# A change to a kernel

A Trainium2 kernel in raw Bass. Each change is traced through the code before it is run; then its result is given, and at the end why.

## The inputs

The reference program's inputs, by name, type and shape:

~~~text
x: float32 [3125, 128]
src: int32 [100000]
dst: int32 [100000]
edge_weight: float32 [100000]
L0_gnn_W1: float32 [3, 128, 128]
L0_gnn_b1: float32 [3, 128]
L0_gnn_W2: float32 [3, 128, 128]
L0_gnn_b2: float32 [3, 128]
L0_gnn_gamma: float32 [3, 128]
L0_gnn_beta: float32 [3, 128]
L1_gnn_W_in: float32 [128, 32]
L1_gnn_b_in: float32 [32]
L1_gnn_Wl0: float32 [32, 128]
L1_gnn_bl0: float32 [128]
L1_gnn_Wr0: float32 [32, 128]
L1_gnn_br0: float32 [128]
L1_gnn_att0: float32 [4, 32]
L1_gnn_bo0: float32 [128]
L1_gnn_g0: float32 [128]
L1_gnn_be0: float32 [128]
L1_gnn_Wl1: float32 [128, 128]
L1_gnn_bl1: float32 [128]
L1_gnn_Wr1: float32 [128, 128]
L1_gnn_br1: float32 [128]
L1_gnn_att1: float32 [4, 32]
L1_gnn_bo1: float32 [128]
L1_gnn_g1: float32 [128]
L1_gnn_be1: float32 [128]
L1_gnn_Wl2: float32 [128, 128]
L1_gnn_bl2: float32 [128]
L1_gnn_Wr2: float32 [128, 128]
L1_gnn_br2: float32 [128]
L1_gnn_att2: float32 [4, 32]
L1_gnn_bo2: float32 [128]
L1_gnn_g2: float32 [128]
L1_gnn_be2: float32 [128]
L1_gnn_W_out: float32 [128, 128]
L1_gnn_b_out: float32 [128]
L2_gnn_hyperedge_weight: float32 [625]
L2_gnn_W: float32 [128, 128]
L2_gnn_b: float32 [128]
L3_gnn_mW1: float32 [257, 128]
L3_gnn_mb1: float32 [128]
L3_gnn_mW2: float32 [128, 128]
L3_gnn_mb2: float32 [128]
L3_gnn_uW1: float32 [256, 128]
L3_gnn_ub1: float32 [128]
L3_gnn_ln_g: float32 [128]
L3_gnn_ln_b: float32 [128]
L3_gnn_uW2: float32 [128, 128]
L3_gnn_ub2: float32 [128]
~~~

## The kernel

This version passes the check below. Parts that the changes do not touch are left out, as marked.

~~~python
from contextlib import ExitStack
from itertools import count
import concourse.bass as bass
from concourse import mybir
F32 = mybir.dt.float32
BF16 = mybir.dt.bfloat16
F16 = mybir.dt.float16
I32 = mybir.dt.int32
ALU = mybir.AluOpType
ACT = mybir.ActivationFunctionType
AX_X = mybir.AxisListType.X
N = 3125
E = 100000
D = 128
HYPER = 625
HEADS, HID = 4, 32
P = 125
WIN = N // P
TILES = E // P
RROWS = 100
TPR = TILES // RROWS
HALF = 4
QUADS = TILES // HALF
RING = 20
STAGES = RING // HALF
HELD = 18
TEAMS = QUADS + WIN - 1
BLOCKS = 14
BSTEPS = TEAMS // BLOCKS
BT = BSTEPS * HALF
SIDE_BLOCKS = BLOCKS // 2
GROUP = BSTEPS // 4
# ... lines 33 to 35 left out
STEPS = TEAMS * HALF
PAIR = 2 * HALF
LOOPS = TEAMS // 2
AHEAD = 4
PAD = STEPS + AHEAD * HALF
ACCW = D + 2 * HEADS + 1
ROW = D + HEADS
BIG = 1.0e30
ROUND = 12582912.0
EPS = 1e-5
PICK = 4
PER = 4
# ... lines 48 to 58 stand in the diff
assert RING % PICK == 0 and FIRST <= GROUP and IDLE in (0, 1) and E // RROWS == 2 * HALF * P and FIRST + PER * LAST == PICKS and LAST < BLOCKS - 1
GROUPS = (WIN + 3) // 4
CHUNK = 261
SIDE = 2 * CHUNK
FIELDS = 6
COLS = FIELDS * SIDE
UNIT = 16
FIVE = 5
assert QUADS % RING == 0 and RING % HALF == 0 and TILES % HALF == 0
assert TEAMS == BLOCKS * BSTEPS and BSTEPS % AHEAD == 0 and GROUP * AHEAD == BSTEPS and BT <= 128
assert TEAMS % AHEAD == 0 and COLS >= N and UNIT ** FIELDS <= 2 ** 24 and WIN % FIVE == 0
assert STEPS % PAIR == 0 and WIN * P == N and TILES * P == E
class Link:
    def __init__(self, eng, sem):
        self.eng, self.sem, self.n = eng, sem, 0
# ... lines 74 to 77 left out
def each(ap, n):
    return ap.unsqueeze(2).broadcast_to([ap.shape[0], ap.shape[1], n])
def rows_of(ap, n):
    return ap.unsqueeze(1).broadcast_to([ap.shape[0], n, ap.shape[1]])
# ... lines 82 to 85 left out
class Scope:
# ... lines 87 to 99 left out
    def sb(self, name, shape, dt=F32):
        return self.ctx.enter_context(self.nc.sbuf_tensor(f"{name}_{self.stage}", shape, dt))
    def ps(self, name, shape, dt=F32):
        return self.ctx.enter_context(self.nc.psum_tensor(f"{name}_{self.stage}", shape, dt))
    def sem(self, name):
        self.used.append(self.nc.alloc_semaphore(f"{name}_{self.stage}"))
        return self.used[-1]
    def sems(self, name):
        return [self.sem(f"{name}{p}") for p in range(2)]
    def block(self):
        return self.ctx.enter_context(self.nc.Block())
PIECES = ((0, 112), (112, P))
def wide(eng, dst, src, sem):
    for lo, hi in PIECES:
        eng.dma_start(dst[lo:hi], src[lo:hi]).then_inc(sem, 16)
def load(nc, pairs):
    with Scope(nc) as sc:
# ... lines 117 to 119 left out
        def _(sp):
            for dst, src in pairs:
                sp.dma_start(dst, src, allow_slow_non_contiguous=dst.shape[0] * dst.shape[-1] < 1000).then_inc(loaded, 16)
            sp.wait_ge(loaded, 16 * len(pairs))
# ... lines 124 to 205 left out
def normalize(nc, y, eps, before=None, gain=None, shift=None, func=None, after=None, store=None):
    with Scope(nc) as sc:
# ... lines 208 to 213 left out
        stored = sc.sem("stored")
        block = sc.block()
        if store is not None:
            @block.sync
            def _(sp):
# ... lines 219 to 221 left out
                sp.wait_ge(stored, 16 * len(PIECES) * (WIN // FIVE))
# ... lines 223 to 316 left out
        for sem in pair:
            eng.sem_inc(sem, 1)
def before(i, unit=1):
# ... lines 320 to 322 left out
def landed(i, dmas=1):
    return 16 * dmas * (i + 1)
# ... lines 325 to 328 left out
    for sem in freed:
# ... lines 330 to 339 left out
def windows_of(nc, eng, g, k, n=AHEAD):
    return nc.values_load_multi_w_load_instructions(g.team_win[0:1, bass.ds(k + 1, n)], engines=(eng.engine,), min_val=0, max_val=WIN - 1,
                                                    skip_runtime_bounds_check_because="prepare counts them up from 0, one for each later window")[1]
# ... lines 343 to 353 left out
    for sem, count in values_ready:
# ... lines 355 to 361 left out
def neighbour_sums(nc, g, table, y):
    width = D + 1
    with Scope(nc) as sc:
# ... lines 365 to 371 left out
        fetched, staged, rows_in, made, summed, added = (sc.sems(x) for x in ("fetched", "staged", "rows_in", "made", "summed", "added"))
# ... lines 373 to 407 left out
def begin(eng, *sems):
    for sem in sems:
        eng.sem_inc(sem, AHEAD)
def after(k, lag=0):
    return k - lag + 1 + AHEAD
def gather_quads(pool, table, rows, now, held_up, staged, kept, rows_in, picks=()):
# ... lines 414 to 422 left out
def pass_quads(sp, g, now, staged, rows_in, here, kept, step_done, held, picks, lead, fetch, fetched, fetching):
    def stage(n, group):
        sp.dma_start(now[:, n, :], g.tile_src[:, bass.ds(HALF * HALF * group, HALF * HALF)]).then_inc(staged[n], 16)
    def free(quad):
        last = sp.value_load(g.quad_done[0:1, bass.ds(quad, 1)], min_val=1 + AHEAD, max_val=TEAMS + AHEAD)
        sp.wait_ge(step_done, last)
        sp.sem_inc(kept, 1)
    def quads(i):
        for q in range(RING):
# ... lines 432 to 435 left out
            if q in picks:
                hold(sp, rows_in[q], landed(i, HALF - 1), fetching)
                sp.wait_ge(fetched[picks.index(q)], landed(i, len(PIECES)))
# ... lines 439 to 468 left out
    def __init__(self, eng, sem, base=0):
        self.eng, self.sem, self.base, self.n = eng, sem, base, 0
# ... lines 471 to 478 left out
def attention(nc, g, table, xl, xr, ft, att, own_att, own_logit):
    SOFT = 37
    with Scope(nc) as sc:
# ... lines 482 to 495 left out
        nodes = sc.sb("nodes", [P, WIN])
        srcs = sc.sb("srcs", [P, GROUP * P], F16)
        hot_n = ft[0:P, :].rearrange("p (w e) -> p w e", e=P)
# ... lines 499 to 519 left out
        late = sums[:, 1, 256:256 + ROW]
        wide_srcs = turn[0:P, 0, 0:GROUP * P]
        held_up_too = sc.sem("held_up_too")
        srcs_in, laid, noded, mixed, evicted, stored, fetching, returned = (sc.sem(x) for x in ("srcs_in", "laid", "noded", "mixed", "evicted", "stored", "fetching", "returned"))
# ... lines 524 to 526 left out
        held_up, warm, own_ready, step, soft, here, kept, spread, reduced, scaled, summed = (sc.sem(x) for x in names)
# ... lines 528 to 537 left out
        def _(sp):
# ... lines 539 to 543 left out
            sp.wait_ge(mixed, len(CUTS) * (PICKS + 1))
# ... lines 545 to 547 left out
        def _(act):
            begin(act, made, tailed)
            act.copy(warmed[:, :], g.eps[0:P, :]).then_inc(warm, 1)
# ... lines 551 to 556 left out
            def widen(c, m, i, q):
                act.wait_ge(hot_in[q], landed(m))
                act.wait_ge(closed, after(c, 2))
                act.copy(hot32[:, q % 2, :], hot[:, q, :]).then_inc(made, 1)
                act.copy(values[:, q % 2, :, D:ACCW], tail[:, bass.ds(HALF * AHEAD * i + HALF * q, HALF), :]).then_inc(tailed, 1)
            flat_srcs = g.picked_src.rearrange("t e -> (t e)")
            def load_srcs(t, n=PER):
                act.dma_start(srcs[:, 0:n * P], flat_srcs[bass.ds(t * P, n * P)].partition_broadcast(P)).then_inc(srcs_in, 16)
            def lay(m, n=PER):
                act.wait_ge(srcs_in, landed(m))
                act.copy(wide_srcs[:, 0:n * P], srcs[:, 0:n * P]).then_inc(laid, 1)
            def store_picked(t, bank=mixture):
                act.wait_ge(mixed, len(CUTS) * (t + 2))
                if not (isinstance(t, int) and t == 0):
                    act.wait_ge(stored, landed(t - 1, len(PIECES)))
                act.copy(picked, bank).then_inc(evicted, 1)
                act.wait_ge(evicted, t + 1)
                wide(act, store[bass.ds(t, 1), :, :].rearrange("a p f -> (a p) f"), picked, stored)
# ... lines 575 to 586 left out
            act.wait_ge(laid, 1)
# ... lines 588 to 591 left out
            act.wait_ge(laid, 2)
# ... lines 593 to 612 left out
            def lay_next(b):
                lay(b + 1)
                act.wait_ge(laid, b + 2)
# ... lines 616 to 633 left out
            last = TEAMS - BSTEPS
# ... lines 635 to 643 left out
            for q in range(2):
                act.wait_ge(hot_t_in[q], landed(TEAMS // AHEAD))
            act.wait_ge(stored, landed(PICKS - 1, len(PIECES)))
            act.wait_ge(srcs_in, landed(LAST + 1))
        @block.tensor
        def _(pe):
            begin(pe, spread, closed)
            pe.sem_inc(mixed, len(CUTS))
            def spread_rows(k, m, q, source):
                p = q % 2
                quad, at, w = source
                own = [parts[:, part, bass.ds(w, 1), :].rearrange("p w f -> p (w f)") for part in range(3)]
                pe.wait_ge(hot_t_in[q], landed(m))
                pe.wait_ge(summed, after(k, 2))
                for j in range(HALF):
                    for part in range(3):
                        pe.matmul(zp[:, p, j, 0:ROW], hot_t[:, q, j * P:(j + 1) * P], own[part], start=part == 0 and j % 2 == 0, stop=False, skip_group_check=True)
                hold(pe, here, (quad & 255) + 1, held_up_too)
                for half in range(2):
                    ins = pe.matmul(zp[:, p, 2 * half:2 * half + 2, 0:ROW], g.ident[0:P, 0:P], rows[:, bass.ds(at, 1), 2 * half:2 * half + 2, :].rearrange("p a j f -> p (a j) f"),
                                    start=False, stop=True, skip_group_check=True)
                ins.then_inc(spread, 1)
# ... lines 666 to 674 left out
            def pick(t, r, bank=mixture):
                pe.wait_ge(noded, len(CUTS) * t + r + 1)
                if r == 0 and not (isinstance(t, int) and t == 0):
                    pe.wait_ge(evicted, t)
                for w in range(*CUTS[r]):
                    ins = pe.matmul(bank, hot_n[:, w, :], xr[:, w, :], start=w == 0, stop=w == WIN - 1)
                ins.then_inc(mixed, 1)
# ... lines 682 to 758 left out
        def _(dve):
            begin(dve, scaled, reduced, summed, weighted, accd)
            def point(t, i, r):
                lo, hi = CUTS[r]
                dve.wait_ge(mixed, len(CUTS) * t + r + 1)
                src = wide_srcs.rearrange("p (t e) -> p t e", e=P)[:, bass.ds(i, 1), :].broadcast_to([P, hi - lo, P])
                dve.tensor_tensor(hot_n[:, lo:hi, :], src, each(nodes[:, lo:hi], P), ALU.is_equal).then_inc(noded, 1)
# ... lines 766 to 768 left out
            dve.wait_ge(laid, 1)
# ... lines 770 to 804 left out
            def weigh(c, i, q, at):
                dve.wait_ge(closed, after(c, 2))
                dve.tensor_tensor(values[:, q % 2, :, 0:D].rearrange("p j (h c) -> p j h c", h=HEADS),
                                  rows[:, bass.ds(at, 1), :, 0:D].rearrange("p a j (h c) -> p (a j) h c", h=HEADS),
                                  tail[:, bass.ds(HALF * AHEAD * i + HALF * q, HALF), 0:HEADS].unsqueeze(3).broadcast_to([P, HALF, HEADS, HID]), ALU.mult).then_inc(weighted, 1)
# ... lines 810 to 814 left out
            def softmax(b):
# ... lines 816 to 852 left out
                first = g.first[:, bass.ds(BT * b, BT)]
# ... lines 854 to 872 left out
            dve.wait_ge(laid, 2)
# ... lines 874 to 877 left out
            def both(b, i, picking):
                first = isinstance(i, int) and i == 0
                for q in range(AHEAD):
                    k = BSTEPS * b + AHEAD * i + q
                    c = k - BSTEPS
                    if picking:
                        choose(b, i, q)
                    for stage, _ in enumerate(logits(k, i, q)):
                        if stage == 0:
                            if q == 0:
                                pairs = step_pairs(nc, dve, g, c)
                            weigh(c, i, q, pairs[q][0])
                        elif q > 1 or not first:
                            add_team(c - 2, (q - 2) % AHEAD, pairs[q][1])
            def rest_of(b, picking):
                with dve.Fori(1, GROUP) as i:
                    both(b, i, picking)
                ws = windows_of(nc, dve, g, BSTEPS * b - 2, 2)
                for q in range(2):
                    add_team(BSTEPS * b - 2 + q, q + 2, ws[q])
                softmax(b)
            with dve.Fori(1, LAST) as b:
                if IDLE == 0:
                    dve.wait_ge(laid, b + 2)
                both(b, 0, IDLE == 0)
                if IDLE:
                    dve.wait_ge(laid, b + 2)
                rest_of(b, True)
            with dve.Fori(LAST, BLOCKS) as b:
                both(b, 0, False)
                rest_of(b, False)
            last = TEAMS - BSTEPS
            def close(i):
                pairs = step_pairs(nc, dve, g, last + AHEAD * i)
                for q in range(AHEAD):
                    c = last + AHEAD * i + q
                    weigh(c, i, q, pairs[q][0])
                    if q > 1 or not isinstance(i, int):
                        add_team(c - 2, (q - 2) % AHEAD, pairs[q][1])
            close(0)
            with dve.Fori(1, GROUP) as i:
                close(i)
            ws = windows_of(nc, dve, g, TEAMS - 2, 2)
            for q in range(2):
                add_team(TEAMS - 2 + q, q + 2, ws[q])
def message_sums(nc, g, table, at, pa, pb):
# ... lines 924 to 930 stand in the diff
        hot = sc.sb("hot", [P, AHEAD, HALF * P], BF16)
        hot_t = sc.sb("hot_t", [P + 3, AHEAD, HALF * P], BF16)
        onehot = sc.sb("onehot", [P, AHEAD, HALF, P])
        own_parts = sc.sb("own_parts", [P + 3, 3, WIN, D], BF16)
# ... lines 935 to 942 stand in the diff
        z, values, picked = (flat[:, e - n:e] for n, e in zip(places, ends_at))
        z = z.rearrange("p (a j f) -> p a j f", a=2, f=D)
        values = values.rearrange("p (a j f) -> p a j f", a=2, f=width)
        picked = picked.rearrange("p (a f) -> p a f", a=2)
# ... lines 947 to 957 stand in the diff
        staged = [sc.sem(f"staged{n}") for n in range(STAGES)]
        hot_in, hot_t_in, ew_in = ([sc.sem(f"{x}{q}") for q in range(AHEAD)] for x in ("hot_in", "hot_t_in", "ew_in"))
        block = sc.block()
        batches = TEAMS // steps
        @block.gpsimd
        def _(pool):
            gather_quads(pool, table, rows, now, held_up, staged, kept, rows_in, OFTEN)
        @block.sync
        def _(sp):
            def fetch(i, q):
                n = OFTEN.index(q)
                sp.wait_ge(stored[n % 2], before(len(OFTEN) // 2 * i + n // 2 + 1, 16 * len(PIECES)))
                wide(sp, rows[:, q, HALF - 1, :], g.more_rows[bass.ds(len(OFTEN) * i + n, 1), :, :].rearrange("a p f -> (a p) f"), fetched[n])
            pass_quads(sp, g, now, staged, rows_in, here, kept, added, HALF, OFTEN, 1, fetch, fetched, fetching)
        @block.scalar
        def _(act):
            begin(act, made, active)
            prime(act, stored)
# ... lines 976 to 982 left out
            def widen(k, m, q):
                act.wait_ge(hot_in[q], landed(m))
                act.wait_ge(summed, after(k, AHEAD))
                for j in range(HALF):
                    ins = act.activation(onehot[:, q, j, :], hot[:, q, j * P:(j + 1) * P], ACT.Identity, scale=g.ew[:, bass.ds(HALF * k + j, 1)])
                ins.then_inc(made, 1)
            def apply(k, p):
                act.wait_ge(added, after(k))
# ... lines 991 to 1055 stand in the diff
            pe.sem_inc(mixed, 2)
            def spread_rows(k, m, q, w):
                p = q % 2
                pe.wait_ge(hot_t_in[q], landed(m))
                pe.wait_ge(ew_in[q], landed(m))
                pe.wait_ge(added, after(k, 2))
                for j in range(HALF):
                    for part in range(3):
                        ins = pe.matmul(zp[:, p, j, :], hot_t[:, q, j * P:(j + 1) * P], own_parts[:, part, bass.ds(w, 1), :].rearrange("p w f -> p (w f)"),
                                        start=part == 0 and j == 0, stop=part == 2, skip_group_check=True)
                ins.then_inc(spread, 1)
            def pick(t, p, r):
                lo, hi = halves[r]
                pe.wait_ge(noded, 2 * t + r + 1)
                if r == 0:
                    pe.wait_ge(evicted, t + 1)
                for w in range(lo, hi):
                    ins = pe.matmul(mixture[:, p, 0:3 * D], hot_n[:, w, :], row_parts[:, w, :, :].rearrange("p k f -> p (k f)"), start=w == 0, stop=w == WIN - 1)
                ins.then_inc(mixed, 1)
            def sum_team(k, q):
                pe.wait_ge(made, after(k))
                pe.wait_ge(active, after(k))
                pe.wait_ge(accd, after(k, 2))
# ... lines 1079 to 1093 stand in the diff
            for t in range(SET):
                for r in range(2):
# ... lines 1096 to 1107 stand in the diff
            begin(dve, added, accd)
            dve.sem_inc(evicted, 2)
            link = Link(dve, step)
            link(dve.tensor_scalar(nodes[:, :], g.iota[0:P, 0:WIN], float(P), g.lane[:, :], ALU.mult, ALU.add))
            link(dve.tensor_scalar(nodes[:, :], nodes[:, :], float(-(N // 2)), None, ALU.add))
            for w in range(0, WIN, FIVE):
                rest = pa[:, w:w + FIVE, :]
                for k in range(3):
                    link(dve.tensor_copy(row_parts[:, w:w + FIVE, k, :], rest))
                    if k < 2:
# ... lines 1118 to 1135 stand in the diff
                    link(dve.tensor_copy(own_parts[:, k, w:w + FIVE, :], rest))
                    if k < 2:
                        link(dve.tensor_tensor(left[:, :, :], rest, own_parts[:, k, w:w + FIVE, :], ALU.subtract))
                    rest = left[:, :, :]
# ... lines 1140 to 1151 stand in the diff
                row = g.acc[:, bass.ds(w, 1), 0:width]
                dve.tensor_tensor(row, row, sums[:, p:p + 1, 0:width], ALU.add).then_inc(accd, 1)
            def add_rows(k, p, quad, slot):
                dve.wait_ge(here, (quad & 255) + 1)
# ... lines 1156 to 1191 stand in the diff
    for k, n in chunks:
        at = slice(512 * k, 512 * k + n)
        if plus is None:
            ins = dve.tensor_copy(out[:, at], bank[:, k, 0:n])
        else:
            ins = dve.tensor_tensor(out[:, at], bank[:, k, 0:n], plus[:, at], ALU.add)
        if taken is not None:
            ins.then_inc(taken, 1)
def scatter_to_sources(nc, g, table, y, out, plus, first=None):
    wide = N + 1
    chunks = [(k, min(512, N - 512 * k)) for k in range((N + 511) // 512)]
    with Scope(nc) as sc:
# ... lines 1204 to 1208 left out
        nodes = sc.sb("nodes", [P, wide], F16)
        hot = sc.sb("hot", [P, 2, wide], BF16)
        zero = sc.sb("zero", [P, 512], BF16)
        bank = sc.ps("bank", [128, len(chunks), 512])
        cleared, finished, noded = sc.sem("cleared"), sc.sem("finished"), sc.sem("noded")
        taken, flat_ready = sc.sem("taken"), sc.sem("flat_ready")
        flat = sc.ps("flat", [P, 512])
        tabled = sc.sem("tabled")
        fetched, staged, rows_in, hot_made, hot_used = (sc.sems(x) for x in ("fetched", "staged", "rows_in", "hot_made", "hot_used"))
        cut = [sc.sems(f"cut{k}") for k in range(3)]
        left = [sc.sems(f"left{k}") for k in range(2)]
# ... lines 1220 to 1226 left out
        def _(pool):
            with pool.If(many_pairs(pool, g)):
                prime(pool, fetched, staged)
                pool.iota(nodes[:, :], pattern=[[1, wide]], base=-(N // 2), channel_multiplier=0,
                          allow_small_or_imprecise_dtypes=True).then_inc(noded, 1)
                pool.wait_ge(tabled, 16)
                with pool.Fori(0, LOOPS) as i:
# ... lines 1234 to 1236 left out
        def _(dve):
            with dve.If(many_pairs(dve, g)):
                prime(dve, hot_made, *cut, *left)
                dve.memset(zero[:, :], 0.0).then_inc(cleared, 1)
                dve.wait_ge(noded, 1)
                with dve.Fori(0, LOOPS) as i:
                    for p in range(2):
                        row = rows[:, p, :, :]
                        dve.wait_ge(rows_in[p], landed(i, HALF))
# ... lines 1246 to 1253 left out
                        for j in range(HALF):
                            b, use = j % 2, HALF * i + 2 * p + j // 2
                            dve.wait_ge(hot_used[b], use + 3)
                            dve.tensor_scalar(hot[:, b, :], nodes[:, :], g.src_key[:, bass.ds(PAIR * i + HALF * p + j, 1)], None,
                                              ALU.is_equal).then_inc(hot_made[b], 1)
# ... lines 1259 to 1291 left out
def count_pairs(nc, g, counts, loads):
    EIGHT, LEAD = 2 * AHEAD, AHEAD
    ROUNDS = TEAMS // EIGHT
    with Scope(nc) as sc:
        nodes = sc.sb("nodes", [P, SIDE], F16)
# ... lines 1297 to 1306 left out
        noded, drawn, cleared, hot_made, loaded, hot_t_made, turned, placed, held_up, held_up_too = (sc.sem(x) for x in names)
        hot_used, copied, slots_in = (sc.sems(x) for x in ("hot_used", "copied", "slots_in"))
# ... lines 1309 to 1311 left out
        kept = lambda i: before(i, 16 * len(PIECES))
        turned_by = lambda k, lag=0: k - lag + 1 + EIGHT
        @block.sync
        def _(sp):
            for dst, src in loads:
                sp.dma_start(dst, src, allow_slow_non_contiguous=dst.shape[0] * dst.shape[-1] < 1000).then_inc(loaded, 16)
# ... lines 1318 to 1336 left out
            for n in range(EIGHT // 2):
                sp.wait_ge(hot_t_kept[n], kept(ROUNDS))
                sp.wait_ge(hot_kept[n], kept(ROUNDS))
            sp.wait_ge(loaded, 16 * len(loads))
        @block.gpsimd
        def _(pool):
            def load_slots(i, h):
                pool.dma_start(spread_slots[:, AHEAD * h:AHEAD * (h + 1), :].rearrange("p a n -> p (a n)"),
                               flat_slots[bass.ds(HALF * P * (EIGHT * i + AHEAD * h), AHEAD * HALF * P)].partition_broadcast(P)).then_inc(slots_in[h], 16)
            for h in range(2):
                load_slots(0, h)
            pool.iota(nodes[:, :], pattern=[[1, SIDE]], base=0, channel_multiplier=0,
                      allow_small_or_imprecise_dtypes=True).then_inc(noded, 1)
# ... lines 1350 to 1354 left out
        def _(dve):
# ... lines 1356 to 1358 left out
            dve.wait_ge(noded, 1)
            def make_hot_t(i, p):
                i, p = i + p // EIGHT, p % EIGHT
                if p % AHEAD == 0:
                    dve.wait_ge(slots_in[p // AHEAD], landed(i))
                if p % 2 == 0:
                    dve.wait_ge(hot_t_kept[p // 2], kept(i))
                dve.wait_ge(turned, turned_by(EIGHT * i + p, EIGHT))
                dve.tensor_scalar(hot_t[:, p, :], spread_slots[:, p, :], g.lane[:, :], None, ALU.is_equal).then_inc(hot_t_made, 1)
            def make_hot(i, p):
                k = EIGHT * i + p
                dve.wait_ge(hot_used[1], after(k, AHEAD))
                for j in range(HALF):
                    s = bass.ds(HALF * k + j, 1)
                    dve.tensor_scalar(hot[:, p % AHEAD, j, :], nodes[:, :], g.src_lo[:, s], g.src_unit[:, s],
                                      ALU.is_equal, ALU.mult).then_inc(hot_made, 1)
# ... lines 1375 to 1424 left out
        def _(act):
# ... lines 1426 to 1428 left out
            def place(i, p):
                i, p = i + p // EIGHT, p % EIGHT
                k = EIGHT * i + p
                if p % 2 == 0:
                    act.wait_ge(hot_kept[p // 2], kept(i))
                act.wait_ge(hot_used[1], after(k, AHEAD))
                act.wait_ge(turned, turned_by(k))
                act.copy(hot_dst[:, p, :].rearrange("p (j n) -> p j n", n=P), back[:, p % AHEAD, 0:HALF, 0:P]).then_inc(placed, 1)
# ... lines 1437 to 1443 left out
            with act.Fori(0, ROUNDS - 1) as i:
                for p in range(EIGHT):
                    if p == 0:
                        ws = windows_of(nc, act, g, EIGHT * i, EIGHT)
                    place(i, p + 1)
                    keep_counts(EIGHT * i + p, ws[p])
            for p in range(EIGHT):
                if p == 0:
                    ws = windows_of(nc, act, g, TEAMS - EIGHT, EIGHT)
# ... lines 1453 to 1455 left out
def sums_from_counts(nc, g, pairs, counts, weight, x, out, plus):
    low = HYPER // P
    chunks = [(k, min(512, N - 512 * k)) for k in range((N + 511) // 512)]
    RISE, KEEP, KINDS = 6, 6, 5
    TOP = FIELDS - 1
    with Scope(nc) as sc:
# ... lines 1462 to 1480 left out
        stored = [sc.sem(f"stored{r}") for r in range(KEEP)]
# ... lines 1482 to 1487 left out
        def _(sp):
            sp.dma_start(hw[:, 0:low, :], weight.rearrange("(w p a) -> p w a", p=P, a=1), allow_slow_non_contiguous=True).then_inc(hw_in, 16)
            sp.dma_start(hw[:, low, :], weight[HYPER - 1:HYPER].partition_broadcast(P), allow_slow_non_contiguous=True).then_inc(hw_in, 16)
# ... lines 1491 to 1493 left out
            for r in range(KEEP):
                sp.wait_ge(stored[r], 16 * len(PIECES) * len(range(r, WIN, KEEP)))
# ... lines 1496 to 1553 left out
        def _(act):
            act.wait_ge(biased, 1)
            for t in range(WIN + TOP - 1):
                for w, f in in_hand(t):
                    if f == TOP and w >= KEEP:
                        act.wait_ge(stored[w % KEEP], 16 * len(PIECES) * (w // KEEP))
# ... lines 1560 to 1583 left out
def cut_rows(dve, link, y, rest, parts, cut, count=WIN):
# ... lines 1585 to 1592 left out
def sums_to_sources(nc, g, table, pairs, y, out, plus=None, count=WIN, meanwhile=None):
# ... lines 1594 to 1636 left out
def sums_to_hyperedges(nc, g, table, pairs, y):
    low = HYPER // P
    with Scope(nc) as sc:
# ... lines 1640 to 1650 left out
        at = lambda w: sums[:, w // 4, (w % 4) * D:(w % 4 + 1) * D]
# ... lines 1652 to 1668 left out
        def _(pe):
# ... lines 1670 to 1689 left out
            pe.matmul(at(4), zero[:, 0:P], zero[:, 0:D], start=False, stop=True, skip_group_check=True).then_inc(finished, 1)
        @block.scalar
        def _(act):
            prime(act, copied)
            with act.Fori(0, WIN // FIVE) as i:
                for b in range(FIVE):
                    act.wait_ge(turned[b], i + 1)
                    act.wait_ge(used[b], before(i))
                    act.copy(counts_t[:, b, :].rearrange("p (w n) -> p w n", n=P), turn[:, b, 0:low, 0:P]).then_inc(copied[b], 1)
# ... lines 1699 to 1701 left out
def prepare(nc, g, sc, src, dst, edge_weight, x, nodes):
# ... lines 1703 to 1708 left out
    g.first = sc.sb("first", [P, PAD])
# ... lines 1710 to 1717 left out
    steps = sc.sb("steps", [P, TEAMS + 2], I32)
# ... lines 1719 to 1725 left out
    g.picked_src = nc.dram_tensor("picked_src", (PICKS + PER, P), F16, kind="Internal").ap()
    g.more_src = nc.dram_tensor("more_src", (MORE, P), F16, kind="Internal").ap()
# ... lines 1728 to 1730 left out
    with Scope(nc) as s1:
# ... lines 1732 to 1740 left out
        ones = s1.sb("ones", [RROWS, P])
        thousand = s1.sb("thousand", [RROWS, 1])
        previous = s1.sb("previous", [RROWS, 1])
        bounds = s1.sb("bounds", [RROWS, LATER])
        below, reached, border = (s1.sb(k, [RROWS, LATER]) for k in ("below", "reached", "border"))
# ... lines 1746 to 1750 left out
        team_past, quad_past = s1.sb("team_past", [LATER, TEAMS], BF16), s1.sb("quad_past", [LATER, QUADS], BF16)
        ones16 = s1.sb("ones16", [LATER, P], BF16)
        eight = s1.sb("eight", [P, 1])
        pick = s1.sb("pick", [RROWS, TPR, STEPS], BF16)
# ... lines 1755 to 1761 left out
        tile_src = s1.sb("tile_src", [P, TILES + RING * HALF], I32)
        quad = s1.sb("quad", [P, TEAMS])
        slot = s1.sb("slot_", [P, TEAMS])
        over = s1.sb("over", [P, QUADS])
        slot_rows = s1.sb("slot_rows", [SIXTY, FIFTEEN, P], F16)
        src16 = s1.sb("src16", [RROWS, 2, P], F16)
        with Scope(nc) as s2:
            names = ("dst_in", "pre_in", "src_in", "ew_in", "pre_set", "zeroed", "drawn", "step", "bordered", "totalled", "compared", "summed")
            dst_in, pre_in, src_in, ew_in, pre_set, zeroed, drawn, step, bordered, totalled, compared, summed = (s2.sem(k) for k in names)
            names = ("sourced", "src_cut", "dst_parted", "src_parted", "ew_cut", "ew_left", "natural", "tiled", "picks", "picked", "kept", "x_in", "slotted", "rows_turned", "rows_kept", "tabled", "halved")
            sourced, src_cut, dst_parted, src_parted, ew_cut, ew_left, natural, tiled, picks, picked, kept, x_in, slotted, rows_turned, rows_kept, tabled, halved = (s2.sem(k) for k in names)
            bank = s2.ps("bank", [P, 8, 512])
            border_rows = bank[0:LATER, 4:6, 0:rlen // 2]
            has_border, rows_below = bank[0:LATER, 0, 0:1], bank[0:LATER, 0, 1:2]
            teams_past, quads_past = bank[:, 1, 0:TEAMS], bank[:, 1, 256:256 + QUADS]
# ... lines 1777 to 1779 left out
            def _(sp):
                sp.dma_start(dst_i[:, :], dst.rearrange("(r l) -> r l", l=rlen)).then_inc(dst_in, 16)
                sp.dma_start(pre_i[1:RROWS, :], dst[rlen - 1:E - 1].rearrange("(r l) -> r l", l=rlen)).then_inc(pre_in, 16)
                sp.dma_start(pre_i[0:1, 1:rlen], dst[0:rlen - 1].rearrange("(r l) -> r l", r=1)).then_inc(pre_in, 16)
                sp.dma_start(src_i[:, :], src.rearrange("(r l) -> r l", l=rlen)).then_inc(src_in, 16)
                sp.dma_start(ew_row[:, :], edge_weight.rearrange("(r l) -> r l", l=rlen)).then_inc(ew_in, 16)
                wide(sp, x[:, :, :], by_window(nodes), x_in)
# ... lines 1787 to 1799 stand in the diff
                pool.memset(pre_i[0:1, 0:1], -1).then_inc(pre_set, 1)
                pool.memset(g.ident[:, :], 0.0).then_inc(zeroed, 1)
                for out, pattern, base, by in ((bounds, [[P, LATER]], P, 0), (bound, [[0, 1]], P, P), (later, [[0, 1]], 1, 1), (teams, [[1, TEAMS]], 0, 0),
                                               (eight, [[0, 1]], 0, TPR), (tile, [[1, STEPS]], 0, 0), (g.iota, [[1, P]], 0, 0), (g.lane, [[0, 1]], 0, 1)):
                    pool.iota(out[:, :], pattern=pattern, base=base, channel_multiplier=by,
# ... lines 1805 to 1809 left out
            def _(act):
                act.wait_ge(sourced, 1)
                act.copy(src_parts[0][:, :], src_row[:, :]).then_inc(src_cut, 1)
                act.wait_ge(ew_in, 16)
                act.copy(ew_parts[0][:, :], ew_row[:, :]).then_inc(ew_cut, 1)
                for k in range(1, 3):
                    act.wait_ge(ew_left, k)
                    act.copy(ew_parts[k][:, :], ew_rest[k - 1][:, :]).then_inc(ew_cut, 1)
                for m in range(0, FIFTEEN, 4):
                    n = min(4, FIFTEEN - m)
                    act.wait_ge(rows_turned, m // 8 + 1)
                    act.copy(slot_rows[:, m:m + n, :], bank[0:SIXTY, m // 4 % 2, 0:n * P].rearrange("p (m l) -> p m l", l=P)).then_inc(rows_kept, 1)
# ... lines 1822 to 1825 left out
            def _(dve):
# ... lines 1827 to 1832 left out
                for t, v in ((g.slot, -1.0), (g.first, 0.0), (g.ew, 0.0), (g.key, -1.0), (g.src_lo, -2000.0), (g.src_unit, 1.0), (g.src_key, -9000.0)):
# ... lines 1834 to 1842 left out
                last = dst_row[:, rlen - 1:rlen]
                link(dve.tensor_scalar(below[:, :], bounds[:, :], last, None, ALU.is_gt))
# ... lines 1845 to 1876 left out
                for b8 in range(TPR):
                    dve.tensor_scalar(pick[:, b8, :], tile[0:RROWS, :], float(b8), None, ALU.is_equal).then_inc(picks, 1)
# ... lines 1879 to 1921 left out
                lo, key, field = g.src_lo[:, 0:STEPS], g.src_key[:, 0:STEPS], got[:, :]
# ... lines 1923 to 1973 left out
def prepare_runs(nc, g, sc):
# ... lines 1975 to 1981 left out
    with Scope(nc) as s1:
# ... lines 1983 to 1987 left out
        step, turned, taken, cols_ready, cols_turned, kept = (s1.sem(x) for x in ("step", "turned", "taken", "cols_ready", "cols_turned", "kept"))
        block = s1.block()
        @block.sync
        def _(sp):
# ... lines 1992 to 1994 left out
            sp.wait_ge(kept, 16 * len(PIECES) * (TURNED - TEAMS))
# ... lines 1996 to 2040 left out
def layer0(nc, g, a, x, table, pairs):
    with Scope(nc) as sc:
# ... lines 2043 to 2047 left out
        loads = [(w1[:, :, :], a["L0_gnn_W1"].rearrange("l i o -> i l o")), (w2[:, :, :], a["L0_gnn_W2"].rearrange("l i o -> i l o"))]
# ... lines 2049 to 2088 left out
def attention_rows(nc, g, i, k, ft, w, att_w, bias, late, own, table, xr, xl, loads):
    per = 3
    groups = [range(v, min(v + per, WIN)) for v in range(0, WIN, per)]
    with Scope(nc) as sc:
        mixed = sc.sb("mixed", [D, D])
# ... lines 2094 to 2097 left out
        def _(sp):
            sp.dma_start(g.features, ft[:, :]).then_inc(moved, 16)
            for dst, src in loads:
                sp.dma_start(dst, src, allow_slow_non_contiguous=True).then_inc(loaded, 16)
# ... lines 2102 to 2105 left out
            sp.wait_ge(loaded, 16 * len(loads))
# ... lines 2107 to 2138 left out
def layer1(nc, g, a, x, table):
# ... lines 2140 to 2145 left out
    with Scope(nc) as sc:
# ... lines 2147 to 2153 left out
        late = sc.sb("late", [P, D])
# ... lines 2155 to 2232 left out
def layer2(nc, g, a, x, table, pairs):
    low = HYPER // P
    with Scope(nc) as sc:
# ... lines 2236 to 2243 left out
        last = sc.sb("last", [P, P])
# ... lines 2245 to 2255 left out
        scatter_to_sources(nc, g, table, he, ft, None, first=(g.weight[:, :], g.beyond[:, :]))
# ... lines 2257 to 2285 left out
        with Scope(nc) as s1:
            turned = s1.sb("turned", [128, P])
            across = s1.ps("across", [128, 2, 512])
            spread, taken, mixed = (s1.sem(k) for k in ("spread", "taken", "mixed"))
# ... lines 2290 to 2306 left out
        sums_to_sources(nc, g, table, pairs, he, ft, count=low, meanwhile=far_edges)
# ... lines 2308 to 2313 left out
def layer3(nc, g, a, x, table, out):
    with Scope(nc) as sc:
        at = sc.sb("at", [128, N])
# ... lines 2317 to 2381 left out
def layer3_rows(nc, g, ft, m1, u1, m2, mb1, ub1, mb2, pa, pb, own, joint, each_edge, table):
    with Scope(nc) as sc:
# ... lines 2384 to 2386 left out
        summed, taken, stored, moved, step, joined, spread, ready = (sc.sem(x) for x in ("summed", "taken", "stored", "moved", "step", "joined", "spread", "ready"))
# ... lines 2388 to 2428 left out
def program(nc, a, out, upto=4):
# ... lines 2430 to 2435 left out
    pairs = nc.dram_tensor("pairs", (WIN, P, COLS), BF16, kind="Internal").ap()
# ... lines 2437 to 2469 left out
~~~

## The check

Each version is built for the chip and then run in the instruction-level simulator with its race detector on. The run must end, and the outputs must be finite and agree with the reference within bounds. A version can fail by a data race, a semaphore race, a deadlock, NaN or inf, wrong values, a read of memory that it has not written, or a refusal by the build. The simulator fills memory that was never written with NaN and refuses most reads of bytes that still belong to an earlier tile.

## Change 1, to the kernel above

~~~diff
--- before.py
+++ after.py
@@ -48,11 +48,13 @@
 FIRST = 2
 PICKS = QUADS // PICK
 PICKED = tuple(range(PICK - 1, RING, PICK))
-EVERY = 2
-MORE = QUADS // EVERY
-OFTEN = tuple(range(EVERY - 1, RING, EVERY))
-SET = AHEAD
+TURN = 10
+CHOSEN = (1, 2, 4, 5, 7, 8, 9)
+OFTEN = tuple(q for q in range(RING) if q % TURN in CHOSEN)
+MORE = len(OFTEN) * (QUADS // RING)
+SET = 5
 SETS = MORE // SET
+HALVES = ((0,), (1,), (2,), (3, 4), (5,), (6,), (7,), (8, 9))
 CUTS = ((0, 9), (9, 17), (17, WIN))
 LAST = (PICKS - FIRST) // PER
 IDLE = GROUP - PER
@@ -924,7 +926,7 @@
     width = D + 1
     halves = ((0, 13), (13, WIN))
     steps = 2 * AHEAD
-    assert MORE == SET * SETS and SETS < TEAMS // steps - 2 and len(OFTEN) % 2 == 0 and 3 * D <= 512 and SET * P <= 512 and N <= 2 * (N - FIVE * D)
+    assert MORE == SET * SETS and SETS == TEAMS // steps and SETS % 2 == 0 and len(OFTEN) % 2 == 0 and 3 * D <= 512 and N + 2 * SET * P < 2 * (N - FIVE * D)
     with Scope(nc) as sc:
         rows = sc.sb("rows", [P, RING, HALF, D])
         now = sc.sb("now", [P, STAGES, HALF * HALF], I32)
@@ -935,8 +937,8 @@
         row_parts = sc.sb("row_parts", [P, WIN, 3, D], BF16)
         left = at[:, N - FIVE * D:N].rearrange("p (w f) -> p w f", f=D)
         nodes = sc.sb("nodes", [P, WIN])
-        srcs = sc.sb("srcs", [P, SET * P], F16)
         hot_n = at.bitcast(BF16)[0:P, 0:WIN * P].rearrange("p (w e) -> p w e", e=P)
+        srcs = at.bitcast(F16)[0:P, N + 1:N + 1 + 2 * SET * P].rearrange("p (a t e) -> p a t e", a=2, e=P)
         flat = pb[0:P, :, :].rearrange("p w f -> p (w f)")
         places = (2 * HALF * D, 2 * HALF * width, 2 * D)
         ends_at = [sum(places[:n + 1]) for n in range(len(places))]
@@ -947,11 +949,11 @@
         zp = sc.ps("zp", [P, 2, HALF, D])
         sums = sc.ps("sums", [P, 2, 512])
         mixture = sc.ps("mixture", [P, 2, 512])
-        spread_srcs = sc.ps("spread_srcs", [P, 512])
+        spread_nodes = sc.ps("spread_nodes", [P, 512])
         kept, here = sc.sem("kept"), sc.sem("here")
         names = ("held_up", "step", "own_ready", "rows_ready", "made", "spread", "added", "active", "summed", "accd")
         held_up, step, own_ready, rows_ready, made, spread, added, active, summed, accd = (sc.sem(x) for x in names)
-        srcs_in, laid, noded, mixed, evicted, fetching = (sc.sem(x) for x in ("srcs_in", "laid", "noded", "mixed", "evicted", "fetching"))
+        srcs_in, noded, mixed, evicted, fetching = (sc.sem(x) for x in ("srcs_in", "noded", "mixed", "evicted", "fetching"))
         stored = sc.sems("stored")
         fetched = [sc.sem(f"fetched{n}") for n in range(len(OFTEN))]
         rows_in = [sc.sem(f"rows_in{q}") for q in range(RING)]
@@ -991,65 +993,57 @@
                 act.wait_ge(summed, after(k, 2))
                 act.activation(values[:, p, :, 0:D], z[:, p, :, :], ACT.Silu).then_inc(active, 1)
             flat_srcs = g.more_src.rearrange("t e -> (t e)")
-            def load_srcs(s):
-                act.dma_start(srcs[:, :], flat_srcs[bass.ds(SET * P * s, SET * P)].partition_broadcast(P)).then_inc(srcs_in, 16)
-            def lay(s):
-                act.wait_ge(srcs_in, landed(s))
-                if not (isinstance(s, int) and s == 0):
-                    act.wait_ge(noded, 2 * SET * s)
-                act.copy(spread_srcs[:, 0:SET * P], srcs[:, :]).then_inc(laid, 1)
-            def load_next(s):
-                act.wait_ge(laid, s)
-                load_srcs(s)
+            def load_srcs(s, p):
+                if not (isinstance(s, int) and s < 2):
+                    act.wait_ge(noded, 2 * SET * (s - 1))
+                act.dma_start(srcs[:, p, :, :].rearrange("p t e -> p (t e)"), flat_srcs[bass.ds(SET * P * s, SET * P)].partition_broadcast(P)).then_inc(srcs_in, 16)
             def store_picked(t, p):
                 act.wait_ge(evicted, t + 1 + 2)
                 wide(act, g.more_rows[bass.ds(t, 1), :, :].rearrange("a p f -> (a p) f"), picked[:, p, :], stored[p])
             def four_quads(k):
                 return step_quads(nc, act, g, k)[0]
-            def batch(b, storing=True, laying=True, loading=True, late=None, last=False):
-                for i in range(2):
-                    first = steps * b + AHEAD * i
-                    if not (last and i == 1):
+            def batch(i, odd, loading=True, storing=True, last=False):
+                b, s = 2 * i + odd, 2 * i + odd + 1
+                for h in range(2):
+                    first = steps * b + AHEAD * h
+                    if not (last and h == 1):
                         quads = four_quads(first + AHEAD - 1)
                     for q in range(AHEAD):
-                        k, e = first + q, AHEAD * i + q
+                        k, e = first + q, AHEAD * h + q
                         apply(k, q % 2)
                         if not (last and e >= steps - 3):
                             load_spread(k + 3, (q + 3) % AHEAD, quads[q])
                         if not (last and e >= steps - 2):
-                            widen(k + 2, 2 * b + i + (q + 2) // AHEAD, (q + 2) % AHEAD)
+                            widen(k + 2, 2 * b + h + (q + 2) // AHEAD, (q + 2) % AHEAD)
                         if not (last and e >= steps - AHEAD):
                             load_hot(k + AHEAD, q)
-                        if storing and e % 2:
-                            store_picked(SET * (b + 1) + e // 2 - 1, (e // 2 + 1) % 2)
-                        if late is not None and e == 1:
-                            store_picked(late, late % 2)
-                        if laying and e == steps - 2:
-                            lay(b + 2)
-                        if laying and loading and e == steps - 1:
-                            load_next(b + 3)
-            load_srcs(0)
+                        if e < 2:
+                            store_picked(SET * (s - 1) + e + 3, (odd + e + 1) % 2)
+                        if storing and e in (3, 5, 6):
+                            j = (3, 5, 6).index(e)
+                            store_picked(SET * s + j, (odd + 1 + j) % 2)
+                        if loading and e == steps - 1:
+                            load_srcs(s + 2, 1 - odd)
+            for s in range(2):
+                load_srcs(s, s)
             for q in range(AHEAD):
                 load_hot(q, q)
             quads = four_quads(0)
             for q in range(3):
                 load_spread(q, q, quads[q])
-            lay(0)
-            load_next(1)
             for q in range(2):
                 widen(q, 0, q)
-            lay(1)
-            load_next(2)
-            for t in range(SET - 1):
+            load_srcs(2, 0)
+            for t in range(3):
                 store_picked(t, t % 2)
-            with act.Fori(0, SETS - 3) as b:
-                batch(b)
-            batch(SETS - 3, loading=False)
-            batch(SETS - 2, laying=False)
-            batch(SETS - 1, storing=False, laying=False, late=MORE - 1)
-            with act.Fori(SETS, batches - 1) as b:
-                batch(b, storing=False, laying=False)
-            batch(batches - 1, storing=False, laying=False, last=True)
+            pairs = batches // 2
+            with act.Fori(0, pairs - 2) as i:
+                for odd in range(2):
+                    batch(i, odd)
+            batch(pairs - 2, 0)
+            batch(pairs - 2, 1, loading=False)
+            batch(pairs - 1, 0, loading=False)
+            batch(pairs - 1, 1, loading=False, storing=False, last=True)
         @block.tensor
         def _(pe):
             begin(pe, spread, summed)
@@ -1079,15 +1073,16 @@
                 for j in range(HALF):
                     ins = pe.matmul(sums[:, q % 2, 0:width], onehot[:, q, j, :], values[:, q % 2, j, :], start=j == 0, stop=j == HALF - 1)
                 ins.then_inc(summed, 1)
-            def batch(b, first=False, picking=True, last=False):
-                for i in range(2):
-                    ws = windows_of(nc, pe, g, steps * b + AHEAD * i + 1)
+            def batch(i, odd, first=False, picking=True, last=False):
+                b = 2 * i + odd
+                for h in range(2):
+                    ws = windows_of(nc, pe, g, steps * b + AHEAD * h + 1)
                     for q in range(AHEAD):
-                        k, e = steps * b + AHEAD * i + q, AHEAD * i + q
+                        k, e = steps * b + AHEAD * h + q, AHEAD * h + q
                         if not (last and e == steps - 1):
-                            spread_rows(k + 1, 2 * b + i + (q + 1) // AHEAD, (q + 1) % AHEAD, ws[q])
-                        if picking:
-                            pick(SET * (b + 1) + e // 2, e // 2 % 2, e % 2)
+                            spread_rows(k + 1, 2 * b + h + (q + 1) // AHEAD, (q + 1) % AHEAD, ws[q])
+                        for n in HALVES[e] if picking else ():
+                            pick(SET * (b + 1) + n // 2, (odd + 1 + n // 2) % 2, n % 2)
                         if not (first and e == 0):
                             sum_team(k - 1, (q - 1) % AHEAD)
             pe.wait_ge(rows_ready, 1)
@@ -1096,12 +1091,14 @@
                     pick(t, t % 2, r)
             pe.wait_ge(own_ready, 1)
             spread_rows(0, 0, 0, windows_of(nc, pe, g, 0, 2)[0])
-            batch(0, first=True)
-            with pe.Fori(1, SETS - 1) as b:
-                batch(b)
-            with pe.Fori(SETS - 1, batches - 1) as b:
-                batch(b, picking=False)
-            batch(batches - 1, picking=False, last=True)
+            batch(0, 0, first=True)
+            batch(0, 1)
+            pairs = batches // 2
+            with pe.Fori(1, pairs - 1) as i:
+                for odd in range(2):
+                    batch(i, odd)
+            batch(pairs - 1, 0)
+            batch(pairs - 1, 1, picking=False, last=True)
             sum_team(TEAMS - 1, AHEAD - 1)
         @block.vector
         def _(dve):
@@ -1118,18 +1115,21 @@
                         link(dve.tensor_tensor(left[0:P, :, :], rest, row_parts[:, w:w + FIVE, k, :], ALU.subtract))
                     rest = left[0:P, :, :]
             dve.sem_inc(rows_ready, 1)
-            def point(t, j, r):
+            def point(s, odd, n):
+                j, r = n // 2, n % 2
                 lo, hi = halves[r]
-                dve.wait_ge(mixed, 2 * t + r + 1)
-                src = spread_srcs[:, j * P:(j + 1) * P].unsqueeze(1).broadcast_to([P, hi - lo, P])
-                dve.tensor_tensor(hot_n[:, lo:hi, :], src, each(nodes[:, lo:hi], P), ALU.is_equal).then_inc(noded, 1)
+                if n == 0:
+                    dve.wait_ge(srcs_in, landed(s))
+                dve.wait_ge(mixed, 2 * SET * s + n + 1)
+                src = srcs[:, odd, j:j + 1, :].broadcast_to([P, hi - lo, P])
+                dve.tensor_tensor(hot_n[:, lo:hi, :], src, each(spread_nodes[:, lo:hi], P), ALU.is_equal).then_inc(noded, 1)
             def evict(t, m, p):
                 dve.wait_ge(mixed, 2 * t + 4)
                 dve.wait_ge(stored[p], before(m, 16 * len(PIECES)))
                 dve.tensor_reduce(picked[:, p, :], mixture[:, p, 0:3 * D].rearrange("p (k f) -> p f k", k=3), AX_X, ALU.add).then_inc(evicted, 1)
-            dve.wait_ge(laid, 1)
-            for r in range(2):
-                point(0, 0, r)
+            link(dve.tensor_copy(spread_nodes[:, 0:WIN], nodes[:, :]))
+            for n in range(2):
+                point(0, 0, n)
             for w in range(0, WIN, FIVE):
                 rest = pb[:, w:w + FIVE, :]
                 for k in range(3):
@@ -1140,12 +1140,11 @@
             link(dve.memset(values[:, :, :, D:width], 1.0))
             link(dve.memset(g.acc[:, :, :], 0.0))
             dve.sem_inc(own_ready, 1)
-            for t in range(1, SET):
-                for r in range(2):
-                    point(t, t, r)
-                evict(t - 1, (t - 1) // 2, (t - 1) % 2)
-            dve.wait_ge(laid, 2)
-            point(SET, 0, 0)
+            for n in range(2, 2 * SET):
+                point(0, 0, n)
+                if n % 2:
+                    evict(n // 2 - 1, (n // 2 - 1) // 2, (n // 2 - 1) % 2)
+            point(1, 1, 0)
             def add_team(k, p, w):
                 dve.wait_ge(summed, after(k))
                 dve.wait_ge(accd, after(k, 1))
@@ -1156,36 +1155,38 @@
                 dve.wait_ge(spread, after(k))
                 dve.wait_ge(active, after(k, 2))
                 dve.tensor_tensor(z[:, p, :, :], zp[:, p, :, :], rows[:, bass.ds(slot, 1), :, :].rearrange("p a j f -> p (a j) f"), ALU.add).then_inc(added, 1)
-            def batch(b, first=False, pointing=True, more=True, evicting=True, late=None):
-                for i in range(2):
-                    k0 = steps * b + AHEAD * i
+            def batch(i, odd, first=False, pointing=True, more=True):
+                b, s = 2 * i + odd, 2 * i + odd + 1
+                for h in range(2):
+                    k0 = steps * b + AHEAD * h
                     quads, slots = step_quads(nc, dve, g, k0)
-                    if not (first and i == 0):
+                    if not (first and h == 0):
                         ws = windows_of(nc, dve, g, k0 - 2)
                     else:
                         ws = (None, None, *windows_of(nc, dve, g, 0, 2))
                     for q in range(AHEAD):
-                        k, e = k0 + q, AHEAD * i + q
+                        k, e = k0 + q, AHEAD * h + q
                         add_rows(k, q % 2, quads[q], slots[q])
                         if pointing and e < steps - 1:
-                            point(SET * (b + 1) + (e + 1) // 2, (e + 1) // 2, (e + 1) % 2)
+                            for n in HALVES[e + 1]:
+                                point(s, 1 - odd, n)
                         elif pointing and more:
-                            dve.wait_ge(laid, b + 3)
-                            point(SET * (b + 2), 0, 0)
-                        if evicting and e % 2 == 0:
-                            t = e // 2 - 1
-                            evict(SET * (b + 1) + t, 2 * (b + 1) + t // 2, t % 2)
-                        if late is not None and e == 0:
-                            evict(late, late // 2, late % 2)
+                            point(s + 1, odd, 0)
+                        if e == 0:
+                            evict(SET * s - 1, SET * i + (SET * odd + SET - 1) // 2, odd % 2)
+                        elif pointing and e in (2, 4, 5, 7):
+                            j = (2, 4, 5, 7).index(e)
+                            evict(SET * s + j, SET * i + (SET * odd + SET + j) // 2, (odd + 1 + j) % 2)
                         if not (first and e < 2):
                             add_team(k - 2, q % 2, ws[q])
-            batch(0, first=True)
-            with dve.Fori(1, SETS - 2) as b:
-                batch(b)
-            batch(SETS - 2, more=False)
-            batch(SETS - 1, pointing=False, evicting=False, late=MORE - 1)
-            with dve.Fori(SETS, batches) as b:
-                batch(b, pointing=False, evicting=False)
+            pairs = batches // 2
+            batch(0, 0, first=True)
+            batch(0, 1)
+            with dve.Fori(1, pairs - 1) as i:
+                for odd in range(2):
+                    batch(i, odd)
+            batch(pairs - 1, 0, more=False)
+            batch(pairs - 1, 1, pointing=False)
             for k in range(TEAMS - 2, TEAMS):
                 add_team(k, k % 2, window_of(dve, g, k))
 def take_sums(dve, bank, chunks, plus, out, taken=None):
@@ -1787,13 +1788,14 @@
                 sp.wait_ge(halved, 1)
                 sp.dma_start(g.picked_src[0:PICKS, :], src16[1:RROWS:2, 1, :]).then_inc(kept, 16)
                 sp.dma_start(g.picked_src[PICKS:PICKS + PER, :], src16[0:PER, 0, :]).then_inc(kept, 16)
-                sp.dma_start(g.more_src, src16[:, 1, :]).then_inc(kept, 16)
+                for n, q in enumerate(CHOSEN):
+                    sp.dma_start(g.more_src[n:MORE:len(CHOSEN), :], src16[q // 2:RROWS:TURN // 2, q % 2, :]).then_inc(kept, 16)
                 sp.wait_ge(tiled, 1)
                 sp.dma_start(g.tile_src, tile_src[:, :]).then_inc(kept, 16)
                 sp.wait_ge(ew_cut, 3)
                 for k in range(3):
                     sp.dma_start(g.ew_rows[k, :].rearrange("(r l) -> r l", l=rlen), ew_parts[k][:, :]).then_inc(kept, 16)
-                sp.wait_ge(kept, 16 * 7)
+                sp.wait_ge(kept, 16 * (len(CHOSEN) + 6))
                 sp.wait_ge(x_in, 16 * len(PIECES))
             @block.gpsimd
             def _(pool):
~~~

### Trace

1. Hunks in order.
 - Constants: OFTEN now comes from TURN and CHOSEN, SET is 5, HALVES is new.
 - The assert on SETS and space changes. `srcs` moves from its own SBUF tensor into `at`, with two buffers. PSUM `spread_srcs` becomes `spread_nodes`. Semaphore `laid` goes.
 - ACT: `lay` is removed, `load_srcs(s, p)` waits on `noded`, and stores are rescheduled.
 - PE: picks follow HALVES, with loops over pairs of batches.
 - DVE: `point` reads `srcs` and `spread_nodes`; evictions are rescheduled, prologue included.
 - `prepare`: seven DMAs into `more_src`, and a new `kept` total.

2. Constants. QUADS = 800 // 4 = 200 and TEAMS = 224. OFTEN has 14 entries, MORE = 14 * 10 = 140, SETS = 28 = 224 // 8, and 28 and 14 are even. The space term is 3125 + 1250 = 4375 < 2 * 2485 = 4970. The assert holds.

3. Is the new `srcs` clear of its neighbours? `hot_n` takes 3125 bf16, bytes 0 to 6250. `srcs` starts at f16 element 3126, byte 6252, and ends at byte 8752. `left` starts at fp32 element 2485, byte 9940. There is no overlap, and the start is a multiple of 4.

4. `prepare`. Row r, half h of `src16` stands for quad 2r + h. `src16[q // 2:RROWS:TURN // 2, q % 2, :]` gives rows q//2 + 5m, hence quads q + 10m, 20 of them, into rows n + 7m of `more_src`. OFTEN index is 7 * (q // 10) + n, so `len(OFTEN) * i + n` names the same row. DMAs on `kept`: 2 + 7 + 1 + 3 = 13 = `len(CHOSEN) + 6`. Whether `halved` covers half 0 of every row is in left-out lines.

5. Operands. `spread_nodes` is PSUM, written by `link(dve.tensor_copy(spread_nodes[:, 0:WIN], nodes[:, :]))` before the first `point`, as fp32. `point` then has one PSUM input and one SBUF input, which is legal: the Trainium skill's PSUM page forbids only two PSUM tensor inputs.

6. Indices of `point`. `mixed` starts at 2, so `2 * SET * s + n + 1` asks for half n - 2 of the chain to be picked, which frees that half of `hot_n`. Parities: in batch b the set is s = b + 1, buffer 1 - odd; right. `evict(t, m, p)` has m = t // 2 and p = t % 2 in every call (for t = 5s + j, m = 5i + (5 odd + 5 + j) // 2). `pick` waits `evicted` ≥ t + 1 with 2 given, so eviction t - 2; right.

7. Steady-state order, middle batch with t0 = 5(b+1). DVE points HALVES[e+1] at step e, PE picks HALVES[e] at e. DVE at e=6 points 8 and 9 and needs picks 6 and 7, which PE does at e = 5 and 6. Evictions at e = 2, 4, 5, 7 of t0..t0+3 need picks n = 1, 3, 5, 7 (PE e = 1, 3, 4, 6) and stores of t-2 (ACT e = 0, 1, 3, 5). Each comes earlier. `load_srcs(s + 2, 1 - odd)` at e = 7 waits `noded` ≥ 10(s+1), met by DVE at e = 6. The batches close.

8. Do rows arrive in time? With about 8 quads per window, quad Q is first met near step 1.125 Q, and 0.7 Q picks are needed against about 0.625 k + 2 stored: a slack of at least one or two picks. A very uneven input could use it up; the input is not shown, so nothing is concluded.

9. Prologue, where the removed `lay` waits went. ACT issues, in order:
 `for s in range(2): load_srcs(s, s)`, then hot loads, spreads, `widen(0)`, `widen(1)`, then `load_srcs(2, 0)`, and only then `for t in range(3): store_picked(t, t % 2)`.
 For s = 2 the guard `isinstance(s, int) and s < 2` is false, so ACT executes `act.wait_ge(noded, 2 * SET * (s - 1))`, that is `noded` ≥ 10. Can DVE reach 10 without a store?

10. DVE prologue, by hand. `noded` rises only in `point`; `pick` asking `2 * t + r + 1` shows that it starts from 0.
 - `point(0, 0, 0)` and `point(0, 0, 1)`: noded = 2.
 - n = 2, 3: noded = 4, then `evict(0, 0, 0)`; m = 0, passes on the priming.
 - n = 4, 5: noded = 6, then `evict(1, 0, 1)`; m = 0, passes.
 - n = 6, 7: noded = 8, then `evict(2, 1, 0)`: `dve.wait_ge(stored[0], before(1, 32))`.
 The body of `before` is left out, but its use is fixed: `fetch` asks `before(... + n // 2 + 1, 32)` for that many finished stores, so `before(1, 32)` means one finished store on `stored[0]`, store 0. Priming alone cannot satisfy it, or fetch 0 would read `more_rows` before any store.

11. Store 0 is issued by ACT's `store_picked(0, 0)`, behind `load_srcs(2, 0)`. ACT needs noded = 10; DVE stands at 8, with n = 8 and 9 behind `evict(2, 1, 0)`. Nobody else increments `noded` or stores into `stored` in the printed lines. PE is no help: it stops for want of `noded` = 9. The cycle is ACT on `noded`, DVE on `stored[0]`.

12. How did the earlier order avoid this? `lay(1)` waited for `noded` ≥ 8, and DVE reached 8 at t = 3 before `evict(2, ...)`; the counts just met. With SET = 5 the requirement is 10, while the second use of `picked` slot 0 still falls after 8. The difference is real, and independent of data or timing.

13. `srcs_in`. `load_srcs(0, 0)` and `load_srcs(1, 1)` are issued back to back on one semaphore, while DVE waits `landed(0)` = 16. The Trainium skill's DMA page says two DMAs in flight on one semaphore can fill such a count together, and that completion is not FIFO per issuing engine. So set 0 may be read before it has landed: a semaphore race is possible here. It persists later: load s + 2 is not ordered after the landing of s + 1.

14. Weighing. The wait cycle of steps 9 to 11 is met on every schedule in the prologue of `message_sums`. The shared `srcs_in` is a second fault, touched slightly earlier but dependent on how completions interleave and on what the detector reports. The forecast is a hang, with a semaphore race as the next likely report.

Verdict before the run: it deadlocks (chance of passing: 3 in 100).

### Result

The version failed with a semaphore race.

~~~text
SemaphoreRace: DVE (I-39304) waits for semaphore $140 srcs_in_66 >= 16, which can be met by Activation (I-34273) (incremented it to 16) and also by Activation (I-34274) (incremented it to 32): on hardware the wait may pass after either.
~~~

## Trying a fix

Step 13 found this: the two increments of `srcs_in_66`, to 16 and 32, are sets 0 and 1, and DVE's wait for 16 is `landed(0)`. Each buffer needs its own semaphore. The ACT and DVE wait cycle of steps 9 to 11 needs `load_srcs(2, 0)` behind the prologue's stores.

~~~diff
--- before.py
+++ after.py
@@ -954,5 +954,6 @@
         names = ("held_up", "step", "own_ready", "rows_ready", "made", "spread", "added", "active", "summed", "accd")
         held_up, step, own_ready, rows_ready, made, spread, added, active, summed, accd = (sc.sem(x) for x in names)
-        srcs_in, noded, mixed, evicted, fetching = (sc.sem(x) for x in ("srcs_in", "noded", "mixed", "evicted", "fetching"))
+        noded, mixed, evicted, fetching = (sc.sem(x) for x in ("noded", "mixed", "evicted", "fetching"))
+        srcs_in = sc.sems("srcs_in")
         stored = sc.sems("stored")
         fetched = [sc.sem(f"fetched{n}") for n in range(len(OFTEN))]
@@ -997,5 +998,5 @@
                 if not (isinstance(s, int) and s < 2):
                     act.wait_ge(noded, 2 * SET * (s - 1))
-                act.dma_start(srcs[:, p, :, :].rearrange("p t e -> p (t e)"), flat_srcs[bass.ds(SET * P * s, SET * P)].partition_broadcast(P)).then_inc(srcs_in, 16)
+                act.dma_start(srcs[:, p, :, :].rearrange("p t e -> p (t e)"), flat_srcs[bass.ds(SET * P * s, SET * P)].partition_broadcast(P)).then_inc(srcs_in[p], 16)
             def store_picked(t, p):
                 act.wait_ge(evicted, t + 1 + 2)
@@ -1034,7 +1035,7 @@
             for q in range(2):
                 widen(q, 0, q)
-            load_srcs(2, 0)
             for t in range(3):
                 store_picked(t, t % 2)
+            load_srcs(2, 0)
             pairs = batches // 2
             with act.Fori(0, pairs - 2) as i:
@@ -1119,6 +1120,4 @@
                 j, r = n // 2, n % 2
                 lo, hi = halves[r]
-                if n == 0:
-                    dve.wait_ge(srcs_in, landed(s))
                 dve.wait_ge(mixed, 2 * SET * s + n + 1)
                 src = srcs[:, odd, j:j + 1, :].broadcast_to([P, hi - lo, P])
@@ -1129,4 +1128,5 @@
                 dve.tensor_reduce(picked[:, p, :], mixture[:, p, 0:3 * D].rearrange("p (k f) -> p f k", k=3), AX_X, ALU.add).then_inc(evicted, 1)
             link(dve.tensor_copy(spread_nodes[:, 0:WIN], nodes[:, :]))
+            dve.wait_ge(srcs_in[0], landed(0))
             for n in range(2):
                 point(0, 0, n)
@@ -1145,4 +1145,5 @@
                 if n % 2:
                     evict(n // 2 - 1, (n // 2 - 1) // 2, (n // 2 - 1) % 2)
+            dve.wait_ge(srcs_in[1], landed(0))
             point(1, 1, 0)
             def add_team(k, p, w):
@@ -1172,4 +1173,5 @@
                                 point(s, 1 - odd, n)
                         elif pointing and more:
+                            dve.wait_ge(srcs_in[odd], landed(i + 1))
                             point(s + 1, odd, 0)
                         if e == 0:
~~~

On each `srcs_in[p]` the next load follows `noded` of the set two earlier, hence DVE's wait for it; the counts are `landed(0)`, then `landed(i + 1)`. Stores 0 and 1 now let `evict(2, 1, 0)` and `evict(3, 1, 1)` pass, `noded` reaches 10, and set 2 loads. The semaphore total is unchanged. Left-out users of `at`, the first half of `src16`, or late rows on uneven input could still fail; a pass is more likely. Chance of passing: 82 in 100.

The patched version passed the check.

The pass confirms both mends together; neither was run alone, and the patched version was not run on a chip. The patch cures the fault and keeps both buffers. `load_srcs(2, 0)` gives up its early issue, though behind `store_picked(0, 0)` is enough. "Each buffer needs its own semaphore" is too strong: a wait for load s - 1 before load s also cures. "The semaphore total is unchanged" does not hold: it is one more than in the failing version.

## Why change 1 failed

The deciding rule is in the message and in the Trainium skill's DMA page: completions of two DMAs sharing a semaphore can fill a count together. The second load is ordered neither after the wait nor after the increments that it counts. In the kernel before the change, `lay(0)` waited for load 0 on ACT, and `load_next` waited on `laid` before issuing the next, so one load was outstanding. In the failing version nothing keeps loads 0 and 1 apart, so a chip could read `srcs` before set 0 has landed: the harm is real.

The trace in hindsight. Step 13 named the fault; step 14 ranked it wrongly. It called the race dependent "on how completions interleave and on what the detector reports". Whether a chip reads stale bytes does depend on how the completions interleave, but the report does not: the two increments are unordered on every schedule, and the message objects to a wait that either can meet. The printed order also decided it: the wait stands in `point(0, 0, 0)`, with `noded` still 0, while the wait cycle closes only at `noded` = 8. Step 14 itself admitted that the race is touched earlier.

The cycle of steps 9 to 11 holds on a recount, but no run showed it, since the race ended the first run. The patched version does not have it: `load_srcs(2, 0)` now follows the three `store_picked` calls. Step 7's "The batches close" covered order and counts only, before `srcs_in` had been examined.

To carry over. When a change double-buffers DMA loads that were issued one at a time, check whether two loads on one semaphore can be in flight at a wait for the first. Rank that unordered pair by where its wait stands in the code, as it needs no special schedule.
